# Rework of the TensorE waits that guard the PSUM bank shared by query projections and output projections

A Trainium2 kernel in raw Bass, reviewed for correctness before it was run.

## The reference

~~~python
import numpy as np
import jax
import jax.numpy as jnp
def _softmax(x, axis=-1):
    return jax.nn.softmax(x, axis=axis)
def _gelu(x):
    return jax.nn.gelu(x, approximate=True)
def _silu(x):
    return jax.nn.silu(x)
def _sigmoid(x):
    return jax.nn.sigmoid(x)
def _layernorm(x, axis=-1, eps=1e-05):
    m = jnp.mean(x, axis=axis, keepdims=True)
    v = jnp.var(x, axis=axis, keepdims=True)
    return (x - m) / jnp.sqrt(v + eps)
def _scatter_add(tgt, idx, src, axis=0):
    return tgt.at[idx].add(src)
def _segment_sum(src, seg, n):
    return jax.ops.segment_sum(src, seg, n)
kernel_name = 'mk_xattn_seq_d1_seqx_r4_e76003'
def setup_inputs(seed: int=0):
    np.random.seed(seed)
    _w = jnp.asarray
    def _rec_inputs():
        import jax
        import jax.numpy as jnp
        _rk = jax.random.key(seed)
        x = -0.0002928 + 1 * jax.random.normal(jax.random.fold_in(_rk, 1), (4, 1024, 256), jnp.float32)
        _lenS = 1024 - jax.random.randint(jax.random.fold_in(_rk, 7), (4,), 0, max(1, 1024 // 4) + 1, jnp.int32)
        _lenS2 = 64 - jax.random.randint(jax.random.fold_in(_rk, 8), (4,), 0, max(1, 64 // 4) + 1, jnp.int32)
        _ctx_1024P = jax.random.normal(jax.random.fold_in(_rk, 11), (4, 16, 256), jnp.float32)
        _ctx_1024c = jax.random.dirichlet(jax.random.fold_in(_rk, 511), 0.3 * jnp.ones((16,), jnp.float32), (4, 64))
        _ctx_1024t = jnp.einsum('bsk,bkd->bsd', _ctx_1024c, _ctx_1024P)
        _ctx_1024t = _ctx_1024t * jax.lax.rsqrt(jnp.mean(jnp.square(_ctx_1024t)) + 1e-12) * 0.953939
        ctx_1024 = -1.39393e-06 + 0.999914 * (_ctx_1024t + 0.3 * jax.random.normal(jax.random.fold_in(_rk, 611), (4, 64, 256), jnp.float32))
        _validS = jnp.arange(1024)[None, :] < _lenS[:, None]
        _validS2 = jnp.arange(64)[None, :] < _lenS2[:, None]
        _causal = jnp.tril(jnp.ones((1024, 1024), dtype=bool))
        mask_BxSxS2_ik1 = jnp.where(jnp.broadcast_to(_validS2[:, None, :], (4, 1024, 64)), 1, 0).astype(jnp.int32)
        return (x, ctx_1024, mask_BxSxS2_ik1)
    x, ctx_1024, mask_BxSxS2_ik1 = _rec_inputs()
    def _L0_xattn_setup():
        import jax, jax.numpy as jnp
        import numpy as np
        D_MODEL = 256
        NUM_HEADS = 16
        D_K = D_MODEL // NUM_HEADS
        LN_EPS = 1e-05
        def _split_heads(x):
            B, S, _ = x.shape
            return x.reshape(B, S, NUM_HEADS, D_K).transpose(0, 2, 1, 3)
        key = jax.random.key(seed)
        ks = jax.random.split(key, 16)
        B, SQ, SK = (2, 512, 512)
        s = 1.0 / np.sqrt(D_MODEL)
        inp = {'query': jax.random.normal(ks[0], (B, SQ, D_MODEL), jnp.float32), 'key': jax.random.normal(ks[1], (B, SK, D_MODEL), jnp.float32), 'value': jax.random.normal(ks[2], (B, SK, D_MODEL), jnp.float32), 'mask': jax.random.randint(ks[3], (B, SQ, SK), 0, 2, jnp.int32), 'w_q': jax.random.normal(ks[4], (D_MODEL, D_MODEL), jnp.float32) * s, 'b_q': jnp.zeros((D_MODEL,), jnp.float32), 'w_k': jax.random.normal(ks[5], (D_MODEL, D_MODEL), jnp.float32) * s, 'b_k': jnp.zeros((D_MODEL,), jnp.float32), 'w_v': jax.random.normal(ks[6], (D_MODEL, D_MODEL), jnp.float32) * s, 'b_v': jnp.zeros((D_MODEL,), jnp.float32), 'w_o': jax.random.normal(ks[7], (D_MODEL, D_MODEL), jnp.float32) * s, 'b_o': jnp.zeros((D_MODEL,), jnp.float32), 'ln_gamma': jnp.ones((D_MODEL,), jnp.float32), 'ln_beta': jnp.zeros((D_MODEL,), jnp.float32)}
        return inp
    _L0_xattn_all = _L0_xattn_setup()
    _L0_xattn_in = {k: v for k, v in _L0_xattn_all.items() if k in ('w_q', 'b_q', 'w_k', 'b_k', 'w_v', 'b_v', 'w_o', 'b_o', 'ln_gamma', 'ln_beta')}
    del _L0_xattn_all
    return {'x': x, 'ctx_1024': ctx_1024, 'mask_BxSxS2_ik1': mask_BxSxS2_ik1, 'L0_xattn_w_q': _L0_xattn_in['w_q'], 'L0_xattn_b_q': _L0_xattn_in['b_q'], 'L0_xattn_w_k': _L0_xattn_in['w_k'], 'L0_xattn_b_k': _L0_xattn_in['b_k'], 'L0_xattn_w_v': _L0_xattn_in['w_v'], 'L0_xattn_b_v': _L0_xattn_in['b_v'], 'L0_xattn_w_o': _L0_xattn_in['w_o'], 'L0_xattn_b_o': _L0_xattn_in['b_o'], 'L0_xattn_ln_gamma': _L0_xattn_in['ln_gamma'], 'L0_xattn_ln_beta': _L0_xattn_in['ln_beta']}
def reference(x, ctx_1024, mask_BxSxS2_ik1, L0_xattn_w_q, L0_xattn_b_q, L0_xattn_w_k, L0_xattn_b_k, L0_xattn_w_v, L0_xattn_b_v, L0_xattn_w_o, L0_xattn_b_o, L0_xattn_ln_gamma, L0_xattn_ln_beta):
    import jax
    import jax.numpy as jnp
    def _L0_xattn_ref(query, key, value, mask, w_q, b_q, w_k, b_k, w_v, b_v, w_o, b_o, ln_gamma, ln_beta):
        import jax, jax.numpy as jnp
        import numpy as np
        D_MODEL = 256
        NUM_HEADS = 16
        D_K = D_MODEL // NUM_HEADS
        LN_EPS = 1e-05
        def _split_heads(x):
            B, S, _ = x.shape
            return x.reshape(B, S, NUM_HEADS, D_K).transpose(0, 2, 1, 3)
        residual = query
        Q = _split_heads(jnp.einsum('bsd,ed->bse', query, w_q) + b_q)
        K = _split_heads(jnp.einsum('bsd,ed->bse', key, w_k) + b_k)
        V = _split_heads(jnp.einsum('bsd,ed->bse', value, w_v) + b_v)
        scores = jnp.einsum('bhqd,bhkd->bhqk', Q, K) / jnp.sqrt(jnp.float32(D_K))
        scores = jnp.where(mask[:, None, :, :] == 0, jnp.float32(-1000000000.0), scores)
        attn = jax.nn.softmax(scores, axis=-1)
        ctx = jnp.einsum('bhqk,bhkd->bhqd', attn, V)
        B, H, SQ, Dk = ctx.shape
        ctx = ctx.transpose(0, 2, 1, 3).reshape(B, SQ, D_MODEL)
        out = jnp.einsum('bsd,ed->bse', ctx, w_o) + b_o + residual
        mu = jnp.mean(out, axis=-1, keepdims=True)
        var = jnp.mean(jnp.square(out - mu), axis=-1, keepdims=True)
        out = (out - mu) * jax.lax.rsqrt(var + LN_EPS) * ln_gamma + ln_beta
        return out
    x = _L0_xattn_ref(x, ctx_1024, ctx_1024, mask_BxSxS2_ik1, L0_xattn_w_q, L0_xattn_b_q, L0_xattn_w_k, L0_xattn_b_k, L0_xattn_w_v, L0_xattn_b_v, L0_xattn_w_o, L0_xattn_b_o, L0_xattn_ln_gamma, L0_xattn_ln_beta)
    return x
_drawn_inputs = setup_inputs
def setup_inputs(seed=0):
    import zlib
    import numpy as np
    out = dict(_drawn_inputs(seed))
    spreads = {'L0_xattn_b_q': (0.0, 0.381),
     'L0_xattn_b_k': (0.0, 0.8),
     'L0_xattn_b_v': (0.0, 0.1),
     'L0_xattn_b_o': (0.0, 0.1),
     'L0_xattn_ln_gamma': (1.0, 0.2),
     'L0_xattn_ln_beta': (0.0, 0.1)}
    factors = {}
    for name, (base, spread) in spreads.items():
        noise = np.random.default_rng([zlib.crc32(name.encode()), seed]).standard_normal(out[name].shape)
        drawn = base * np.exp(spread * noise) if base else spread * noise
        out[name] = jnp.asarray(drawn.astype(out[name].dtype))
    for name, factor in factors.items():
        out[name] = (out[name] * factor).astype(out[name].dtype)
    return out
~~~

## The kernel before

This version deadlocked:

~~~text
DeadlockException: Deadlock detected!
simulate(): machine quiescent with 7 timeline(s) still parked — deadlock:
  core 0 I-105: parked on SemWait { wait: SyncWait { sync_type: semaphore, id: 128, ant_name: Some("qe_done"), wait_mode: sem_ge_imm, wait_value: Some(6), wait_reg: None }, receive_overhead_ns: 0 }
  core 0 I-1269: parked on SemWait { wait: SyncWait { sync_type: semaphore, id: 117, ant_name: Some("q_done"), wait_mode: sem_ge_imm, wait_value: Some(6), wait_reg: None }, receive_overhead_ns: 8 }
  core 0 I-1271: parked on DeviceAcquire { device: Engine { engine: Activation, component: WAIT_STAGE }, role: OTHER, parts: DeviceParts { mask: 65535, mode: 0 } }
  core 0 I-1273: parked on DeviceAcquire { device: Engine { engine: Activation, component: WAIT_STAGE }, role: OTHER, parts: DeviceParts { mask: 65535, mode: 0 } }
  core 0 I-1577: parked on SemWait { wait: SyncWait { sync_type: semaphore, id: 118, ant_name: Some("max_done"), wait_mode: sem_ge_imm, wait_value: Some(17), wait_reg: None }, receive_overhead_ns: 11 }
  core 0 I-2108: parked on SemWait { wait: SyncWait { sync_type: semaphore, id: 127, ant_name: Some("xh_done"), wait_mode: sem_ge_imm, wait_value: Some(5), wait_reg: None }, receive_overhead_ns: 8 }
  core 0 I-389: parked on SemWait { wait: SyncWait { sync_type: semaphore, id: 140, ant_name: Some("res_done"), wait_mode: sem_ge_imm, wait_value: Some(1), wait_reg: None }, receive_overhead_ns: 12 }
  Core 0: PE waits for DVE, DVE waits for PE.
[cut]
~~~

~~~python
from contextlib import ExitStack
import numpy as np
import concourse.bass as bass
from concourse import mybir
F32 = mybir.dt.float32
F32R = mybir.dt.float32r
I32 = mybir.dt.int32
ALU = mybir.AluOpType
ACT = mybir.ActivationFunctionType
AX_X = mybir.AxisListType.X
P = 128
BATCHES, QUERIES, KEYS, D = 4, 1024, 64, 256
HEADS = 16
DK = D // HEADS
CHUNK = 512
TILES = CHUNK // P
PER_BATCH = QUERIES // CHUNK
CHUNKS = BATCHES * PER_BATCH
PAIRS = HEADS // 2
QUADS = 4
PC = D // P
SCALE = float(DK) ** -0.5
BIG = 2.0 ** 100
EPS = 1e-5
NQ, NM = 3, 4
BLOCKS = CHUNK // 32
IDENT, PAIR_BLOCK, HALF_BLOCK = 0, P, P + 2
SELECT = HALF_BLOCK + 4
ONES = SELECT + 4
CONSTS = ONES + 32
def build(nc, xT, x, maskT, ctxT, wq, wk, wv, wo, bias_cols, bias_rows, consts, out):
    with ExitStack() as ctx:
        def sb(name, shape, dt=F32):
            return ctx.enter_context(nc.sbuf_tensor(name, shape, dt))
        def bank(name, n=1):
            return ctx.enter_context(nc.psum_tensor(name, [P, n, 512], F32))
        def sem(name):
            return ctx.enter_context(nc.semaphore(name))
        con = sb("con", [P, CONSTS])
        bcol = sb("bcol", [P, 4])
        brow = sb("brow", [P, 4, D])
        ctx_t = sb("ctx_t", [P, PC, BATCHES + 1, KEYS])
        wq_sb = sb("wq_sb", [P, PC, D])
        wk_sb = sb("wk_sb", [P, PC, D])
        wv_sb = sb("wv_sb", [P, PC, D])
        wo_sb = sb("wo_sb", [P, PC, D])
        wq_h = sb("wq_h", [P, PC, D], F32R)
        wq_l = sb("wq_l", [P, PC, D], F32R)
        both_id = sb("both_id", [P, 2, KEYS], F32R)
        select = sb("select", [P, 2, 2, KEYS], F32R)
        kt = sb("kt", [P, 2, BATCHES, KEYS])
        k_pair = sb("k_pair", [P, BATCHES, 2, 2, KEYS])
        k_half = sb("k_half", [P, 2, 2, 2, 4, KEYS], F32R)
        v_bd = sb("v_bd", [P, BATCHES, PAIRS, 32])
        xt_sb = sb("xt_sb", [P, 2, PC, CHUNK])
        xt_h = sb("xt_h", [P, 2, PC, CHUNK], F32R)
        xt_l = sb("xt_l", [P, 2, PC, CHUNK], F32R)
        m_sb = sb("m_sb", [P, 2, CHUNK], I32)
        mask = sb("mask", [P, NM, CHUNK], F32R)
        q_sb = sb("q_sb", [P, NQ, 2, CHUNK])
        q_mask = sb("q_mask", [P, 2, 2, 2, CHUNK], F32R)
        nmax = sb("nmax", [P, 2, TILES, P])
        neg = sb("neg", [P, 2, CHUNK], F32R)
        probs = sb("probs", [P, 2, QUADS, CHUNK])
        den_t = sb("den_t", [P, BLOCKS, 32])
        rec_t = sb("rec_t", [P, BLOCKS, 2])
        rec = sb("rec", [P, CHUNK])
        cn = sb("cn", [P, 2, 2, CHUNK])
        x_sb = sb("x_sb", [P, 3, TILES, D])
        res = sb("res", [P, 2, TILES, D])
        stat = sb("stat", [P, 2, TILES, 6])
        mv = sb("mv", [P, 2, TILES, 2])
        veps = sb("veps", [P, 2, TILES])
        rstd = sb("rstd", [P, 2, TILES])
        nmean = sb("nmean", [P, 2, TILES])
        shift = sb("shift", [P, 2, TILES])
        half_neg = sb("half_neg", [P, TILES])
        y = sb("y", [P, 2, TILES, D])
        ps_s = bank("ps_s", 4)
        ps_c = bank("ps_c")
        ps_d = bank("ps_d")
        ps_w = bank("ps_w", 2)
        in_con, in_ctx, in_wk, in_wq, in_wv, in_wo, in_rows, in_bias = (sem(n) for n in (
            "in_con", "in_ctx", "in_wk", "in_wq", "in_wv", "in_wo", "in_rows", "in_bias"))
        in_xt = [sem(f"in_xt{i}") for i in range(2)]
        in_mask = [sem(f"in_mask{i}") for i in range(2)]
        in_x = [sem(f"in_x{i}") for i in range(3)]
        k_done, v_done, q_done, max_done, turn_done = (sem(n) for n in (
            "k_done", "v_done", "q_done", "max_done", "turn_done"))
        s_done, pv_done, pd_done, o_done = sem("s_done"), sem("pv_done"), sem("pd_done"), sem("o_done")
        wqh_done, const_done, kid_done, xh_done, qe_done = (sem(n) for n in (
            "wqh_done", "const_done", "kid_done", "xh_done", "qe_done"))
        e_done, neg_done, y_done = sem("e_done"), sem("neg_done"), sem("y_done")
        wql_done, kt_done, vbd_done, nm_done = (sem(n) for n in ("wql_done", "kt_done", "vbd_done", "nm_done"))
        dent_done, rect_done, rec_done, cn_done = (sem(n) for n in ("dent_done", "rect_done", "rec_done", "cn_done"))
        res_done, bn_done, mv_done = sem("res_done"), sem("bn_done"), sem("mv_done")
        last_gam_done, last_bet_done = sem("last_gam_done"), sem("last_bet_done")
        fill_done, khalf_done, kpair_done, xl_done, mask_done, xb_done = (sem(n) for n in (
            "fill_done", "khalf_done", "kpair_done", "xl_done", "mask_done", "xb_done"))
        ln_done, gam_done, bet_done = sem("ln_done"), sem("gam_done"), sem("bet_done")
        mk_in = [sem(f"mk_in{i}") for i in range(2)]
        q_in = [[sem(f"q_in{j}_{i}") for i in range(2)] for j in range(2)]
        stored = [sem(f"stored{i}") for i in range(2)]
        LAST = CHUNKS - 1
        GROUPS = 2 * CHUNKS
        HALVES = 2 * TILES
        def rows(half):
            return slice(64 * half, 64 * half + 64)
        def quad_rows(quad):
            return slice(32 * quad, 32 * quad + 32)
        def query_bank(c, j):
            return ps_s[:, j] if c == 0 else ps_s[:, 0] if (c, j) == (1, 0) else ps_w[:, 0]
        def max_bank(c, i):
            return ps_s[:, 2 + i % 2] if c == 0 else ps_w[:, 1]
        def value_bank(b):
            return (ps_c, ps_d)[b // 2]
        def out_bank(c, i):
            n = 2 * c + i - (2 * LAST - 3)
            return ps_w[:, n % 2 if n >= 0 else 0]
        def y_of(c):
            return xt_sb[:, c % 2].rearrange("p a (t d) -> p (a t) d", d=D) if c == LAST else y[:, c % 2]
        def new_batch(step):
            return step // 2 + 1 if step % 2 == 0 and step // 2 + 1 < BATCHES else None
        block = ctx.enter_context(nc.Block())
        @block.sync
        def _(sp):
            def load_xt(c):
                if c >= 2:
                    sp.wait_ge(xl_done, c - 1)
                    sp.wait_ge(xh_done, c - 1)
                sp.dma_start(xt_sb[:, c % 2], xT[c]).then_inc(in_xt[c % 2], 16)
            def load_mask(c):
                if c >= 2:
                    sp.wait_ge(mask_done, c - 1)
                sp.dma_start(m_sb[:, c % 2], maskT[c].unsqueeze(0).to_broadcast([2, KEYS, CHUNK])
                             ).then_inc(in_mask[c % 2], 16)
            def load_x(c):
                if c >= 3:
                    sp.wait_ge(res_done, 2 * (c - 2))
                sp.dma_start(x_sb[:, c % 3], x[c]).then_inc(in_x[c % 3], 16)
            def copy_mask(c):
                sp.wait_ge(mask_done, c + 1)
                if c >= 2:
                    sp.wait_ge(max_done, HALVES * (c - 1))
                for half in range(2):
                    other = rows(1 - half)
                    sp.dma_start(q_mask[other, c % 2, half].bitcast(F32),
                                 mask[other, c % NM].bitcast(F32).unsqueeze(1).to_broadcast([64, 2, CHUNK])
                                 ).then_inc(mk_in[c % 2], 16)
            def copy_queries(c, j):
                sp.wait_ge(qe_done, 2 * c + j + 1)
                if c >= 2:
                    sp.wait_ge(max_done, HALVES * (c - 1))
                for half in range(2):
                    sp.dma_start(q_mask[rows(half), c % 2, half, j].bitcast(F32), q_sb[rows(half), c % NQ, j]
                                 ).then_inc(q_in[j][c % 2], 16)
            def store(c):
                sp.wait_ge(bet_done, 2 * (c + 1))
                sp.dma_start(out[c], y_of(c)).then_inc(stored[c % 2], 16)
            def store_half(c, i):
                if (c, i) == (LAST - 1, 0):
                    sp.wait_ge(bet_done, 2 * c + 1)
                elif c == LAST - 1:
                    sp.wait_ge(last_bet_done, 1)
                else:
                    sp.wait_ge(last_bet_done, 1 + 2 * (i + 1))
                two = slice(2 * i, 2 * i + 2)
                sp.dma_start(out[c, :, two], y_of(c)[:, two]).then_inc(stored[c % 2], 16)
            sp.dma_start(wq_sb[:], wq).then_inc(in_wq, 16)
            load_xt(0)
            load_mask(0)
            load_xt(1)
            sp.dma_start(wv_sb[:], wv).then_inc(in_wv, 16)
            load_mask(1)
            sp.dma_start(brow[:], bias_rows.to_broadcast([P, 4, D])).then_inc(in_rows, 16)
            copy_mask(0)
            load_mask(2)
            load_xt(2)
            copy_queries(0, 0)
            copy_mask(1)
            copy_queries(0, 1)
            load_xt(3)
            load_mask(3)
            sp.dma_start(wo_sb[:], wo).then_inc(in_wo, 16)
            load_x(0)
            copy_queries(1, 0)
            copy_queries(1, 1)
            load_x(1)
            load_x(2)
            for s in range(CHUNKS):
                if s + 4 < CHUNKS:
                    load_xt(s + 4)
                    load_mask(s + 4)
                if s + 2 < CHUNKS:
                    copy_mask(s + 2)
                if s >= 2 and s + 1 < CHUNKS:
                    load_x(s + 1)
                if s >= 3:
                    store(s - 3)
                if s + 2 < CHUNKS:
                    copy_queries(s + 2, 0)
                    copy_queries(s + 2, 1)
            store(LAST - 2)
            for c, i in ((LAST - 1, 1), (LAST - 1, 0), (LAST, 0), (LAST, 1)):
                store_half(c, i)
            for c in (LAST - 1, LAST):
                sp.wait_ge(stored[c % 2], 16 * (c // 2 + 2))
        @block.tensor
        def _(pe):
            def project_keys():
                pe.wait_ge(in_ctx, 16)
                pe.wait_ge(in_wk, 16)
                for j in range(2):
                    for d in range(PC):
                        mm = pe.matmul(ps_w[:, 1, j * 256:j * 256 + 256], wk_sb[:, d, j * P:(j + 1) * P],
                                       ctx_t[:, d, 0:BATCHES], start=d == 0, stop=d == PC - 1)
                mm.then_inc(k_done, 1)
            def project_values(b):
                if b == 0:
                    pe.wait_ge(in_wv, 16)
                for d in range(PC):
                    mm = pe.matmul(value_bank(b)[:, 0, (b % 2) * 256:(b % 2) * 256 + 256],
                                   ctx_t[:, d, b:b + 2].rearrange("p b k -> p (b k)"), wv_sb[:, d],
                                   start=d == 0, stop=d == PC - 1)
                mm.then_inc(v_done, 1)
            def project_queries(c, j, part=range(PC)):
                if 0 in part:
                    pe.wait_ge(xh_done, c + 1)
                    if (c, j) == (0, 0):
                        pe.wait_ge(wqh_done, 1)
                        pe.wait_ge(wql_done, 1)
                    if (c, j) == (1, 0):
                        pe.wait_ge(qe_done, 1)
                    elif 2 <= c <= 3:
                        pe.wait_ge(qe_done, 2 * c + j)
                    if c >= 3 or (c, j) == (2, 1):
                        n = 2 * c + j - 5
                        if n >= 0:
                            pe.wait_ge(res_done, n + 1)
                    pe.wait_ge(xl_done, c + 1)
                for d in part:
                    for w, a in ((wq_h, xt_h), (wq_l, xt_h), (wq_h, xt_l)):
                        mm = pe.matmul(query_bank(c, j), w[:, d, j * P:(j + 1) * P], a[:, c % 2, d],
                                       start=d == 0 and w is wq_h and a is xt_h,
                                       stop=d == PC - 1 and a is xt_l)
                if PC - 1 in part:
                    mm.then_inc(q_done, 1)
            def max_scores(c, i):
                j, t = divmod(i, TILES)
                b = c // PER_BATCH
                if i == 0:
                    pe.wait_ge(mk_in[c % 2], 16 * 2 * (c // 2 + 1))
                    pe.wait_ge(khalf_done, 4 * (b + 1))
                    pe.wait_ge(kid_done, 2 if b == 0 else 4)
                if t == 0:
                    pe.wait_ge(q_in[j][c % 2], 16 * 2 * (c // 2 + 1))
                if c == 0:
                    if i >= 2:
                        pe.wait_ge(nm_done, i - 1)
                elif i == 0:
                    pe.wait_ge(neg_done, c)
                else:
                    pe.wait_ge(nm_done, HALVES * c + i)
                for half in range(2):
                    mm = pe.matmul(max_bank(c, i)[:, half * 256:half * 256 + 256],
                                   q_mask[:, c % 2, half, j, t * P:(t + 1) * P],
                                   k_half[:, b % 2, half, j].rearrange("p h k -> p (h k)"),
                                   start=True, stop=True)
                mm.then_inc(max_done, 1)
            def turn_max(c):
                pe.wait_ge(nm_done, HALVES * (c + 1))
                if c == 0:
                    pe.wait_ge(in_con, 16)
                    pe.wait_ge(kt_done, 2)
                for t in range(TILES):
                    mm = pe.transpose(ps_w[:, 1, t * P:(t + 1) * P], nmax[:, c % 2, t], con[:, IDENT:IDENT + P])
                mm.then_inc(turn_done, 1)
            def scores(c, j):
                g = 2 * c + j
                b = c // PER_BATCH
                if g == 0:
                    pe.wait_ge(qe_done, 3)
                    pe.wait_ge(nm_done, HALVES)
                    pe.wait_ge(const_done, 2)
                    pe.wait_ge(kpair_done, 2)
                else:
                    pe.wait_ge(qe_done, g + 1)
                    pe.wait_ge(e_done, QUADS * g)
                for quad in range(QUADS):
                    r = quad_rows(quad)
                    pe.matmul(ps_s[:, quad], k_pair[r, b, j].rearrange("p h k -> p (h k)"), q_sb[r, c % NQ, j],
                              start=True, stop=False)
                pe.wait_ge(mask_done, c + 1)
                for quad in range(QUADS):
                    r = rows(quad % 2)
                    pe.matmul(ps_s[:, quad], both_id[r].rearrange("p h k -> p (h k)"), mask[r, c % NM],
                              start=False, stop=False)
                pe.wait_ge(neg_done, c + 1)
                for quad in range(QUADS):
                    r = slice(32 * quad, 32 * quad + 4)
                    pe.matmul(ps_s[:, quad], select[r, j].rearrange("p h k -> p (h k)"), neg[r, c % 2],
                              start=False, stop=True).then_inc(s_done, 1)
            def values(c, j):
                g = 2 * c + j
                b = c // PER_BATCH
                if g == 0:
                    pe.wait_ge(vbd_done, 5)
                else:
                    pe.wait_ge(cn_done, g)
                for quad in range(QUADS):
                    pe.wait_ge(e_done, QUADS * g + quad + 1)
                    mm = pe.matmul(ps_c[quad_rows(quad), 0], v_bd[:, b, QUADS * j + quad], probs[:, g % 2, quad],
                                   start=True, stop=True)
                mm.then_inc(pv_done, 1)
                for quad in range(QUADS):
                    mm = pe.matmul(ps_d[quad_rows(quad), 0], con[:, ONES:ONES + 32], probs[:, g % 2, quad],
                                   start=True, stop=True)
                mm.then_inc(pd_done, 1)
            def output(c, i, t):
                if t == 0:
                    if (c, i) == (0, 0):
                        pe.wait_ge(in_wo, 16)
                    pe.wait_ge(cn_done, 2 * (c + 1))
                    n = 2 * c + i
                    if n + 5 < GROUPS:
                        pe.wait_ge(qe_done, n + 6)
                    elif n == 2 * LAST - 3:
                        pe.wait_ge(res_done, n)
                    elif n == 2 * LAST - 2:
                        pe.wait_ge(neg_done, CHUNKS)
                    else:
                        pe.wait_ge(res_done, n if n < 2 * LAST - 2 else n - 1)
                for j in range(PC):
                    mm = pe.matmul(out_bank(c, i)[:, t * 256:t * 256 + 256],
                                   cn[:, c % 2, j, (2 * i + t) * P:(2 * i + t + 1) * P], wo_sb[:, j],
                                   start=j == 0, stop=j == PC - 1)
                if t == 1:
                    mm.then_inc(o_done, 1)
            project_keys()
            project_queries(0, 0)
            project_queries(0, 1)
            project_values(0)
            project_values(1)
            max_scores(0, 0)
            project_values(2)
            max_scores(0, 1)
            project_values(3)
            max_scores(0, 2)
            for j in range(2):
                for d in range(PC):
                    project_queries(1, j, (d,))
                    max_scores(0, 3 + 2 * j + d)
            max_scores(0, 7)
            turn_max(0)
            for s in range(CHUNKS):
                front, ahead = s + 1, s + 2
                scores(s, 0)
                if front < CHUNKS:
                    max_scores(front, 0)
                if s >= 2:
                    output(s - 2, 1, 0)
                if front < CHUNKS:
                    max_scores(front, 1)
                if s >= 2:
                    output(s - 2, 1, 1)
                if front < CHUNKS:
                    max_scores(front, 2)
                if s >= 1:
                    values(s - 1, 1)
                if front < CHUNKS:
                    max_scores(front, 3)
                if ahead < CHUNKS:
                    project_queries(ahead, 0)
                scores(s, 1)
                if front < CHUNKS:
                    max_scores(front, 4)
                if s >= 1:
                    output(s - 1, 0, 0)
                if front < CHUNKS:
                    max_scores(front, 5)
                if s >= 1:
                    output(s - 1, 0, 1)
                if front < CHUNKS:
                    max_scores(front, 6)
                values(s, 0)
                if front < CHUNKS:
                    max_scores(front, 7)
                if ahead < CHUNKS:
                    project_queries(ahead, 1)
                if front < CHUNKS:
                    turn_max(front)
            for t in range(2):
                output(LAST - 1, 1, t)
            values(LAST, 1)
            for i in range(2):
                for t in range(2):
                    output(LAST, i, t)
        @block.scalar
        def _(act):
            def high_x(c):
                act.wait_ge(in_xt[c % 2], 16 * (c // 2 + 1))
                if c >= 2:
                    act.wait_ge(q_done, 2 * (c - 1))
                act.activation(xt_h[:, c % 2], xt_sb[:, c % 2], ACT.Copy).then_inc(xh_done, 1)
            def queries_out(c, j):
                act.wait_ge(q_done, 2 * c + j + 1)
                if c >= NQ:
                    act.wait_ge(s_done, PAIRS * (c - NQ + 1))
                    act.wait_ge(max_done, HALVES * (c - NQ + 1))
                act.activation(q_sb[:, c % NQ, j], query_bank(c, j), ACT.Identity,
                               bias=bcol[:, j:j + 1]).then_inc(qe_done, 1)
            def identity_rows(slot):
                for half in range(2):
                    other = rows(1 - half)
                    act.activation(k_half[other, slot, half].rearrange("p j h k -> p (j h) k"),
                                   con[other, IDENT + 64 * (1 - half):IDENT + 64 * (1 - half) + KEYS].unsqueeze(1)
                                   .to_broadcast([64, 8, KEYS]), ACT.Copy).then_inc(kid_done, 1)
            def exponentials(c, j):
                g = 2 * c + j
                if g >= 2:
                    act.wait_ge(pd_done, g - 1)
                for quad in range(QUADS):
                    act.wait_ge(s_done, QUADS * g + quad + 1)
                    act.activation(probs[:, g % 2, quad], ps_s[:, quad], ACT.Exp).then_inc(e_done, 1)
            def negative_max(c):
                act.wait_ge(turn_done, c + 1)
                if c >= 2:
                    act.wait_ge(s_done, PAIRS * (c - 1))
                act.activation(neg[:, c % 2], ps_w[:, 1], ACT.Copy).then_inc(neg_done, 1)
            def normalised(c, order=range(TILES)):
                act.wait_ge(ln_done, 4 * (c + 1))
                if c >= 2:
                    act.wait_ge(stored[c % 2], 16 * (c // 2))
                for t in order:
                    act.activation(y[:, c % 2, t], res[:, c % 2, t], ACT.Identity, bias=shift[:, c % 2, t:t + 1],
                                   scale=rstd[:, c % 2, t:t + 1]).then_inc(y_done, 1)
            act.dma_start(wk_sb[:], wk).then_inc(in_wk, 16)
            act.dma_start(ctx_t[:], ctxT).then_inc(in_ctx, 16)
            act.dma_start(con[:], consts).then_inc(in_con, 16)
            act.dma_start(bcol[:], bias_cols).then_inc(in_bias, 16)
            act.wait_ge(in_wq, 16)
            act.activation(wq_h[:], wq_sb[:], ACT.Copy).then_inc(wqh_done, 1)
            high_x(0)
            act.wait_ge(in_con, 16)
            identity_rows(0)
            act.wait_ge(in_bias, 16)
            queries_out(0, 0)
            high_x(1)
            queries_out(0, 1)
            for h in range(2):
                act.activation(both_id[rows(h)], con[rows(h), IDENT + 64 * h:IDENT + 64 * h + KEYS].unsqueeze(1)
                               .to_broadcast([64, 2, KEYS]), ACT.Copy).then_inc(const_done, 1)
            act.activation(select[:].rearrange("p j h k -> p (j h) k"),
                           con[:, SELECT:SELECT + 4].unsqueeze(2).to_broadcast([P, 4, KEYS]),
                           ACT.Copy).then_inc(const_done, 1)
            queries_out(1, 0)
            high_x(2)
            queries_out(1, 1)
            negative_max(0)
            for s in range(CHUNKS):
                exponentials(s, 0)
                if s + 3 < CHUNKS:
                    high_x(s + 3)
                if s + 2 < CHUNKS:
                    queries_out(s + 2, 0)
                if s == 0:
                    identity_rows(1)
                if s == LAST:
                    normalised(s - 2)
                exponentials(s, 1)
                if 2 <= s < LAST:
                    normalised(s - 2)
                if s + 2 < CHUNKS:
                    queries_out(s + 2, 1)
                if s + 1 < CHUNKS:
                    negative_max(s + 1)
            normalised(LAST - 1, (2, 3, 0, 1))
        @block.vector
        def _(dve):
            def low_x(c):
                dve.wait_ge(xh_done, c + 1)
                dve.tensor_tensor(xt_l[:, c % 2], xt_sb[:, c % 2], xt_h[:, c % 2].bitcast(F32),
                                  ALU.subtract).then_inc(xl_done, 1)
            def first_half_keys():
                dve.wait_ge(kt_done, 2)
                for j in range(2):
                    for half in range(2):
                        r = rows(half)
                        dve.tensor_tensor(k_half[r, 0, half, j],
                                          kt[r, j, 0].unsqueeze(1).to_broadcast([64, 4, KEYS]),
                                          con[r, HALF_BLOCK:HALF_BLOCK + 4].unsqueeze(2).to_broadcast([64, 4, KEYS]),
                                          ALU.mult).then_inc(khalf_done, 1)
            def maxima(c, i):
                j, t = divmod(i, TILES)
                dve.wait_ge(max_done, HALVES * c + i + 1)
                if c >= 2:
                    dve.wait_ge(turn_done, c - 1)
                elif (c, i) == (0, 0):
                    dve.wait_ge(fill_done, 1)
                dve.tensor_reduce(nmax[:, c % 2, t].rearrange("p (q r) -> p q r", r=32)[:, :, 2 * j:2 * j + 2],
                                  max_bank(c, i).rearrange("p (q h k) -> p q h k", h=2, k=KEYS),
                                  AX_X, ALU.max, negate=True).then_inc(nm_done, 1)
            def value_blocks():
                dve.wait_ge(v_done, BATCHES)
                dve.wait_ge(fill_done, 3)
                dve.wait_ge(in_rows, 16)
                for h, b, n, first in ((0, 0, 2, 0), (0, 2, 2, 2), (1, 0, 2, 1), (1, 2, 1, 3), (1, 3, 1, 0)):
                    r, e = rows(h), slice(16 * h, 16 * h + 16)
                    dve.tensor_tensor(
                        v_bd[r, first:first + n, :, e],
                        value_bank(b)[r, 0].rearrange("k (b p e) -> k b p e", b=2, e=32)[:, b % 2:b % 2 + n, :, e],
                        brow[r, 0].rearrange("k (p e) -> k p e", e=32)[:, :, e].unsqueeze(1)
                        .to_broadcast([64, n, PAIRS, 16]), ALU.add).then_inc(vbd_done, 1)
            def divide(c, j):
                g = 2 * c + j
                dve.wait_ge(pd_done, g + 1)
                dve.transpose(den_t[:].rearrange("p b r -> p (b r)"), ps_d[:, 0]).then_inc(dent_done, 1)
                dve.wait_ge(dent_done, g + 1)
                dve.reciprocal(rec_t[:], den_t[:, :, 0:2]).then_inc(rect_done, 1)
                dve.wait_ge(rect_done, g + 1)
                if g >= 1:
                    dve.wait_ge(cn_done, g)
                dve.transpose(rec[:], rec_t[:].rearrange("p b h -> p (b h)").unsqueeze(2)
                              .to_broadcast([P, 2 * BLOCKS, DK])).then_inc(rec_done, 1)
                dve.wait_ge(rec_done, g + 1)
                dve.wait_ge(pv_done, g + 1)
                if c >= 2:
                    dve.wait_ge(o_done, 2 * (c - 1))
                dve.tensor_tensor(cn[:, c % 2, j], ps_c[:, 0], rec[:], ALU.mult).then_inc(cn_done, 1)
            def residual(c, i):
                dve.wait_ge(o_done, 2 * c + i + 1)
                dve.wait_ge(xb_done, c + 1)
                if c >= 2:
                    dve.wait_ge(y_done, TILES * (c - 1))
                two = slice(2 * i, 2 * i + 2)
                dve.tensor_tensor(res[:, c % 2, two], out_bank(c, i).rearrange("p (t d) -> p t d", t=2),
                                  x_sb[:, c % 3, two], ALU.add).then_inc(res_done, 1)
            def moments(c, i):
                n = 2 * c + i + 1
                dve.wait_ge(res_done, n)
                if c >= 2:
                    dve.wait_ge(ln_done, 4 * (c - 1))
                for t in (2 * i, 2 * i + 1):
                    dve.bn_stats(stat[:, c % 2, t], res[:, c % 2, t]).then_inc(bn_done, 1)
                dve.wait_ge(bn_done, 2 * n)
                for t in (2 * i, 2 * i + 1):
                    dve.bn_aggr(mv[:, c % 2, t], stat[:, c % 2, t]).then_inc(mv_done, 1)
            def affine():
                c, two = LAST - 1, slice(2, 4)
                dve.wait_ge(y_done, TILES * c + 2)
                dve.tensor_tensor(y[:, c % 2, two], y[:, c % 2, two], brow[:, 2].unsqueeze(1).to_broadcast([P, 2, D]),
                                  ALU.mult).then_inc(last_gam_done, 1)
                dve.wait_ge(last_gam_done, 1)
                dve.tensor_tensor(y[:, c % 2, two], y[:, c % 2, two], brow[:, 3].unsqueeze(1).to_broadcast([P, 2, D]),
                                  ALU.add).then_inc(last_bet_done, 1)
            def centred(i):
                c = LAST
                dve.wait_ge(mv_done, TILES * c + 2 * i + 2)
                for t in (2 * i, 2 * i + 1):
                    dve.scalar_tensor_tensor(y_of(c)[:, t], res[:, c % 2, t], mv[:, c % 2, t, 0:1], brow[:, 2],
                                             ALU.subtract, ALU.mult).then_inc(last_gam_done, 1)
            def scaled(i):
                c = LAST
                dve.wait_ge(ln_done, 4 * c + 2 * (i + 1))
                dve.wait_ge(last_gam_done, 1 + 2 * (i + 1))
                for t in (2 * i, 2 * i + 1):
                    dve.scalar_tensor_tensor(y_of(c)[:, t], y_of(c)[:, t], rstd[:, c % 2, t:t + 1], brow[:, 3],
                                             ALU.mult, ALU.add).then_inc(last_bet_done, 1)
            dve.wait_ge(wqh_done, 1)
            dve.tensor_tensor(wq_l[:], wq_sb[:], wq_h[:].bitcast(F32), ALU.subtract).then_inc(wql_done, 1)
            low_x(0)
            dve.wait_ge(k_done, 1)
            dve.wait_ge(in_con, 16)
            dve.wait_ge(in_bias, 16)
            for j in range(2):
                dve.tensor_scalar(kt[:, j], ps_w[:, 1, j * 256:j * 256 + 256].rearrange("p (b k) -> p b k", k=KEYS),
                                  bcol[:, 2 + j:3 + j], SCALE, ALU.add, ALU.mult).then_inc(kt_done, 1)
            first_half_keys()
            low_x(1)
            for i in range(HALVES):
                maxima(0, i)
            value_blocks()
            for s in range(CHUNKS):
                front = s + 1
                if front < CHUNKS:
                    maxima(front, 0)
                    maxima(front, 1)
                if s >= 2:
                    residual(s - 2, 1)
                if front < CHUNKS:
                    maxima(front, 2)
                if s >= 2:
                    moments(s - 2, 1)
                if front < CHUNKS:
                    maxima(front, 3)
                if s >= 1:
                    divide(s - 1, 1)
                if front < CHUNKS:
                    maxima(front, 4)
                    maxima(front, 5)
                if s >= 1:
                    residual(s - 1, 0)
                if front < CHUNKS:
                    maxima(front, 6)
                if s >= 1:
                    moments(s - 1, 0)
                if front < CHUNKS:
                    maxima(front, 7)
                divide(s, 0)
            residual(LAST - 1, 1)
            moments(LAST - 1, 1)
            divide(LAST, 1)
            affine()
            dve.wait_ge(xl_done, CHUNKS)
            residual(LAST, 0)
            moments(LAST, 0)
            centred(0)
            residual(LAST, 1)
            moments(LAST, 1)
            scaled(0)
            centred(1)
            scaled(1)
        @block.gpsimd
        def _(pool):
            def low_x(c):
                pool.wait_ge(xh_done, c + 1)
                pool.wait_ge(xl_done, c)
                pool.wait_ge(q_done, 2 * (c - 1))
                pool.tensor_tensor(xt_l[:, c % 2], xt_sb[:, c % 2], xt_h[:, c % 2].bitcast(F32),
                                   ALU.subtract).then_inc(xl_done, 1)
            def mask_values(c):
                pool.wait_ge(in_mask[c % 2], 16 * (c // 2 + 1))
                if c >= NM:
                    pool.wait_ge(s_done, PAIRS * (c - NM + 1))
                    pool.wait_ge(max_done, HALVES * (c - NM + 1))
                pool.tensor_scalar(mask[:, c % NM], m_sb[:, c % 2], 0.0, -BIG,
                                   ALU.is_equal, ALU.mult).then_inc(mask_done, 1)
            def half_keys(b):
                if b >= 2:
                    pool.wait_ge(max_done, HALVES * PER_BATCH * (b - 1))
                pool.wait_ge(xl_done, 2 * b + 1)
                for half in range(2):
                    r = rows(half)
                    pool.wait_ge(khalf_done, 4 * b + 2 * half)
                    for j in range(2):
                        pool.tensor_tensor(k_half[r, b % 2, half, j],
                                           kt[r, j, b].unsqueeze(1).to_broadcast([64, 4, KEYS]),
                                           con[r, HALF_BLOCK:HALF_BLOCK + 4].unsqueeze(2).to_broadcast([64, 4, KEYS]),
                                           ALU.mult).then_inc(khalf_done, 1)
                pool.wait_ge(khalf_done, 4 * (b + 1))
            def pair_keys(j):
                pool.tensor_tensor(k_pair[:, :, j], kt[:, j].unsqueeze(2).to_broadcast([P, BATCHES, 2, KEYS]),
                                   con[:, PAIR_BLOCK:PAIR_BLOCK + 2].unsqueeze(1).unsqueeze(3)
                                   .to_broadcast([P, BATCHES, 2, KEYS]), ALU.mult).then_inc(kpair_done, 1)
            def with_bias(c):
                pool.wait_ge(in_x[c % 3], 16 * (c // 3 + 1))
                pool.tensor_tensor(x_sb[:, c % 3], x_sb[:, c % 3],
                                   brow[:, 1].unsqueeze(1).to_broadcast([P, TILES, D]), ALU.add).then_inc(xb_done, 1)
            def deviations(c):
                i = c % 2
                pool.wait_ge(mv_done, TILES * (c + 1))
                if c >= 2:
                    pool.wait_ge(y_done, TILES * (c - 1))
                pool.tensor_scalar(veps[:, i], mv[:, i, :, 1], EPS, 1.0, ALU.add, ALU.mult).then_inc(ln_done, 1)
                pool.tensor_scalar(nmean[:, i], mv[:, i, :, 0], -1.0, 0.0, ALU.mult, ALU.add).then_inc(ln_done, 1)
                pool.wait_ge(ln_done, 4 * c + 2)
                pool.tensor_tensor(rstd[:, i], veps[:, i], half_neg[:], ALU.pow).then_inc(ln_done, 1)
                pool.wait_ge(ln_done, 4 * c + 3)
                pool.tensor_tensor(shift[:, i], nmean[:, i], rstd[:, i], ALU.mult).then_inc(ln_done, 1)
            def last_deviations(k):
                c, two = LAST, slice(2 * k, 2 * k + 2)
                i = c % 2
                pool.wait_ge(mv_done, TILES * c + 2 * k + 2)
                pool.tensor_scalar(veps[:, i, two], mv[:, i, two, 1], EPS, 1.0, ALU.add, ALU.mult).then_inc(ln_done, 1)
                pool.wait_ge(ln_done, 4 * c + 2 * k + 1)
                pool.tensor_tensor(rstd[:, i, two], veps[:, i, two], half_neg[:, two], ALU.pow).then_inc(ln_done, 1)
            def affine(c, i):
                two = slice(2 * i, 2 * i + 2)
                pool.wait_ge(y_done, TILES * (c + 1) if c == LAST - 1 else TILES * c + 2 * i + 2)
                pool.tensor_tensor(y[:, c % 2, two], y[:, c % 2, two], brow[:, 2].unsqueeze(1).to_broadcast([P, 2, D]),
                                   ALU.mult).then_inc(gam_done, 1)
                pool.wait_ge(gam_done, 2 * c + i + 1)
                pool.tensor_tensor(y[:, c % 2, two], y[:, c % 2, two], brow[:, 3].unsqueeze(1).to_broadcast([P, 2, D]),
                                   ALU.add).then_inc(bet_done, 1)
            pool.memset(nmax[:], 0.0).then_inc(fill_done, 1)
            pool.memset(v_bd[:], 0.0).then_inc(fill_done, 1)
            pool.memset(half_neg[:], -0.5).then_inc(fill_done, 1)
            mask_values(0)
            mask_values(1)
            pool.wait_ge(in_con, 16)
            pool.wait_ge(kt_done, 2)
            pair_keys(0)
            pair_keys(1)
            mask_values(2)
            low_x(2)
            pool.wait_ge(in_rows, 16)
            pool.wait_ge(fill_done, 3)
            for s in range(CHUNKS):
                if s >= 3:
                    affine(s - 3, 0)
                    affine(s - 3, 1)
                if s + 3 < CHUNKS:
                    low_x(s + 3)
                if new_batch(s):
                    half_keys(new_batch(s))
                if s >= 2:
                    deviations(s - 2)
                with_bias(s)
                if s + 3 < CHUNKS:
                    mask_values(s + 3)
            affine(LAST - 2, 0)
            affine(LAST - 2, 1)
            deviations(LAST - 1)
            affine(LAST - 1, 0)
            last_deviations(0)
            last_deviations(1)
def kernel(x, ctx_1024, mask_BxSxS2_ik1, L0_xattn_w_q, L0_xattn_b_q, L0_xattn_w_k, L0_xattn_b_k, L0_xattn_w_v,
           L0_xattn_b_v, L0_xattn_w_o, L0_xattn_b_o, L0_xattn_ln_gamma, L0_xattn_ln_beta):
    import concourse.bacc as bacc
    from concourse.bass_utils import run_bass_kernel_spmd
    x, ctx, mask = (np.asarray(a) for a in (x, ctx_1024, mask_BxSxS2_ik1))
    def weight(w):
        return np.ascontiguousarray(np.asarray(w).T.reshape(PC, P, D).transpose(1, 0, 2))
    chunks = x.reshape(CHUNKS, CHUNK, D)
    consts = np.zeros((P, CONSTS), np.float32)
    row = np.arange(P)
    consts[row, IDENT + row] = 1
    for h in range(2):
        consts[row, PAIR_BLOCK + h] = row % 32 // DK == h
    consts[row, HALF_BLOCK + row % 64 // DK] = 1
    consts[row, ONES + row // 64] = 1
    for j in range(2):
        for h in range(2):
            for quad in range(QUADS):
                consts[32 * quad + 2 * j + h, SELECT + 2 * j + h] = 1
    arrays = {
        "xT": np.ascontiguousarray(chunks.transpose(0, 2, 1).reshape(CHUNKS, PC, P, CHUNK).transpose(0, 2, 1, 3)),
        "x": np.ascontiguousarray(chunks.reshape(CHUNKS, TILES, P, D).transpose(0, 2, 1, 3)),
        "maskT": np.ascontiguousarray(mask.reshape(CHUNKS, CHUNK, KEYS).transpose(0, 2, 1)),
        "ctxT": np.ascontiguousarray(
            ctx[[*range(BATCHES), 0]].transpose(2, 0, 1).reshape(PC, P, BATCHES + 1, KEYS).transpose(1, 0, 2, 3)),
        "wq": weight(L0_xattn_w_q), "wk": weight(L0_xattn_w_k),
        "wv": weight(L0_xattn_w_v), "wo": weight(L0_xattn_w_o),
        "bias_cols": np.ascontiguousarray(np.concatenate(
            [np.asarray(b).reshape(PC, P).T for b in (L0_xattn_b_q, L0_xattn_b_k)], axis=1)),
        "bias_rows": np.stack([np.asarray(b) for b in (
            L0_xattn_b_v, L0_xattn_b_o, L0_xattn_ln_gamma, L0_xattn_ln_beta)])[None],
        "consts": consts,
    }
    nc = bacc.Bacc("TRN2", target_bir_lowering=False, num_devices=1)
    args = [nc.dram_tensor(n, a.shape, mybir.dt.from_np(a.dtype), kind="ExternalInput").ap()
            for n, a in arrays.items()]
    out = nc.dram_tensor("out", (CHUNKS, P, TILES, D), F32, kind="ExternalOutput").ap()
    build(nc, *args, out)
    r = run_bass_kernel_spmd(nc, [arrays], core_ids=[0])
    return r.results[0]["out"].transpose(0, 2, 1, 3).reshape(BATCHES, QUERIES, D)
~~~

## The change

The change makes the TensorE waits match the order in which query projections and output projections take turns in `ps_w[:, 0]`. Projections up to group 6 follow another projection and wait for ScalarE to copy that one out (`qe_done`). Later projections follow an output tile and wait for VectorE's residual add (`res_done`). Each output waits for the projection issued just before it, and the last outputs, which have no projection between them, wait on residuals or on the final `neg_done`.

~~~diff
--- before.py
+++ after.py
@@ -230,14 +230,12 @@
                         pe.wait_ge(wqh_done, 1)
                         pe.wait_ge(wql_done, 1)
                     if (c, j) == (1, 0):
                         pe.wait_ge(qe_done, 1)
-                    elif 2 <= c <= 3:
+                    elif c >= 2 and 2 * c + j < 7:
                         pe.wait_ge(qe_done, 2 * c + j)
-                    if c >= 3 or (c, j) == (2, 1):
-                        n = 2 * c + j - 5
-                        if n >= 0:
-                            pe.wait_ge(res_done, n + 1)
+                    elif c >= 2:
+                        pe.wait_ge(res_done, 2 * c + j - 6)
                     pe.wait_ge(xl_done, c + 1)
                 for d in part:
                     for w, a in ((wq_h, xt_h), (wq_l, xt_h), (wq_h, xt_l)):
                         mm = pe.matmul(query_bank(c, j), w[:, d, j * P:(j + 1) * P], a[:, c % 2, d],
@@ -321,16 +319,16 @@
                     if (c, i) == (0, 0):
                         pe.wait_ge(in_wo, 16)
                     pe.wait_ge(cn_done, 2 * (c + 1))
                     n = 2 * c + i
-                    if n + 5 < GROUPS:
-                        pe.wait_ge(qe_done, n + 6)
-                    elif n == 2 * LAST - 3:
+                    if n + 6 < GROUPS:
+                        pe.wait_ge(qe_done, n + 7)
+                    elif n < 2 * LAST - 2:
                         pe.wait_ge(res_done, n)
                     elif n == 2 * LAST - 2:
                         pe.wait_ge(neg_done, CHUNKS)
                     else:
-                        pe.wait_ge(res_done, n if n < 2 * LAST - 2 else n - 1)
+                        pe.wait_ge(res_done, n - 1)
                 for j in range(PC):
                     mm = pe.matmul(out_bank(c, i)[:, t * 256:t * 256 + 256],
                                    cn[:, c % 2, j, (2 * i + t) * P:(2 * i + t + 1) * P], wo_sb[:, j],
                                    start=j == 0, stop=j == PC - 1)
~~~

## The check

The check is the build for the chip, then a run in the instruction-level simulator with its race detector on. The run must end, and the outputs must be finite and agree with the reference within bounds. The ways it can end:

A. it passes
B. a data race: two accesses to the same memory (SBUF, PSUM or DRAM) that nothing orders, a PSUM bank conflict among them
C. a semaphore race: a wait that different increments can meet, or an increment or clear that is not ordered with a wait and can change what the wait sees
D. deadlock or hang: instructions wait on each other for ever, whether the build finds the cycle, the simulator stops, or the run times out
E. NaN or inf turns up in an output or on the way
F. wrong values: finite, but they differ from the reference by more than the check allows
G. a read of memory that was never written or still holds another tile's data, or an access out of bounds
H. the build refuses the kernel: no space, an operand or instruction that the hardware rules do not allow, or a check of the builder such as low-precision accumulation
I. the chip stops the program with an error

## The review, before the run

**Bank `ps_w[:, 0]`.** This is the changed area. Write a projection as m = 2c+j and an output as n = 2c+i. From the TensorE loop, the bank is used in this order:
- m3, m4, m5, m6, n0, m7
- n1, m8, n2, m9, and so on to n8, m15
- n9, n10, n11, n13, n15

n12 and n14 go to `ps_w[:, 1]`.

**Projections.**
- m4, m5 and m6 follow m3, m4 and m5. They take `pe.wait_ge(qe_done, 2 * c + j)`, which is 4, 5 and 6, and these are exact.
- m7 follows n0 and `res_done` must be 1; `2 * c + j - 6` gives 1.
- m8 follows n1 and gets 2. m15 follows n8 and gets 9. All match.
- m3 is the first user of the bank and needs no wait.

**Outputs.**
- n0 follows m6 and needs `qe_done` 7. n9 follows m15 and needs 16. `n + 7` under `n + 6 < GROUPS` gives both.
- n10 and n11 need `res_done` 10 and 11, and `n < 2 * LAST - 2` supplies n.
- n12 enters bank 1 after `turn_max(7)` and waits `neg_done` 8.
- n13, n14 and n15 reuse the banks of n11, n12 and n13. They need 12, 13 and 14, which is `n - 1`.

**Deadlock.** The old wait asked for `res_done` 1 at m5, before any output had been issued. Each new wait was checked for a producer that can run first:
- m(2s+4) needs `residual(s-2, 1)`. VectorE runs it after `maxima(s+1, 1)`, and its output precedes m(2s+4) on TensorE.
- m(2s+5) needs `residual(s-1, 0)`, whose output is earlier in the same TensorE trip. That residual needs `divide(s-1, 1)`, fed by `values(s-1, 1)` earlier in the trip, and `with_bias(s-1)` from the GpSimd trip before.
- n(2s-2) needs `queries_out(s+2, 0)`. ScalarE issues it before `exponentials(s, 1)`, and its projection is already behind TensorE.
- n(2s-3) needs `queries_out(s+1, 1)` from the previous ScalarE trip.
- `normalised(s-2)` stands before `queries_out(s+2, 1)`. It needs `moments(s-2, 1)`, fed by outputs early in trip s, so no cycle closes.
- At s = 7, `normalised(5)` precedes `exponentials(7, 1)`. It needs output (5,1), which TensorE issues before `scores(7, 1)`.
- The sync queue's `load_x(s+1)` and `store(s-3)` wait only on work that needs nothing later in that queue.

**Other PSUM banks.** `ps_w[:, 1]` is ordered by `kt_done`, `nm_done` and `neg_done`, and for n14 by `res_done`. `ps_s` is ordered by `e_done`, and `ps_c` and `ps_d` by `vbd_done` and then `cn_done`. Output halves t=0 and t=1 run back to back within their bank, with no projection between them.

**SBUF reuse.**
- `q_sb` has three slots, guarded by `s_done` and `max_done` at 8(c-2).
- `mask` has four slots, guarded at 8(c-3).
- `probs` waits `pd_done` g-1, `cn` waits `o_done`, and `res` waits `y_done`.
- `xt_sb` as the last output tile is guarded by `dve.wait_ge(xl_done, CHUNKS)`.

**Semaphores.** `xl_done` and `khalf_done` have two writers each, and GpSimd waits for the earlier counts before adding. The final `stored` target is 80 for each parity: three full stores plus two halves. `last_bet_done` reaches 5 and `bet_done` reaches 13, as the stores ask.

**Least trusted place.** `pe.wait_ge(const_done, 2)` covers the two `both_id` writes but not the third increment, from `select`. The same `scores(0, 0)` also waits `qe_done` 3 and later `neg_done` 1. Both come from ScalarE instructions behind `select`. The Trainium skill's PSUM page calls the ScalarE queue strict FIFO, so the read is ordered. The deadlocked run had already passed this point: its VectorE had moved on to `max_done` 17.

**Numerics and reads.** The change touches no data path. `nmax` and `v_bd` are filled before use, masked scores go to -2^100 and exp gives 0. The rounded maximum is shared by numerator and denominator.

Chances: A 88%, B 4%, C 1%, D 4%, E 0.5%, F 1.5%, G 0.5%, H 0.4%, I 0.1%.
Forecast: A

## The result

The version passed the check. It also gave the right result on a Trainium2 chip.

## Why

**The earlier stop.** The deadlocked version had TensorE parked on `res_done` 1. In `project_queries(2, 1)`, n was 2·2+1−5 = 0, so `pe.wait_ge(res_done, n + 1)` asked for 1. That call is near the end of TensorE's trip s=0.

Only `residual(0, 0)` gives that count. It needs `output(0, 0)`, which TensorE issues in trip s=1, after the wait.

VectorE was parked on `max_done` 17. This is `maxima(2, 0)`, since HALVES·2+0+1 = 17, and it stands in VectorE's trip s=1 ahead of `residual(0, 0)`. Its producer `max_scores(2, 0)` is also in TensorE's trip s=1. Each engine therefore waited for the other.

**Projections into `ps_w[:, 0]`.** Number projections m = 2c+j and outputs n = 2c+i. TensorE uses the bank as m3, m4, m5, m6, n0, m7, n1, m8, and so on to n8, m15.
- Projections m4 to m6 follow another projection. `elif c >= 2 and 2 * c + j < 7:` makes them wait for `qe_done` m.
- From m7 on, the previous user is n = m−7. `pe.wait_ge(res_done, 2 * c + j - 6)` asks for exactly that residual.

VectorE runs the residuals in the order of n, so the count identifies the tile. Asking for one more would make m7 wait for n1, which TensorE issues a trip later. That would deadlock again (not run).

**Outputs into the same bank.** Output n, up to n9, follows projection n+6, and `pe.wait_ge(qe_done, n + 7)` waits until ScalarE has copied it out. The old line asked for `n + 6`, one projection short. The deadlock came before any output ran, so that slip was never reached.

For even n up to 8, a reading of the code finds no other order. For n0, `scores(1, 1)` has waited for `e_done` 12, which `exponentials(1, 0)` gives, and ScalarE runs `queries_out(3, 0)` after that. With `n + 6`, output n0 could overwrite m6 while ScalarE still reads it (not run).

For odd n up to 9 there is a second guard. Earlier in the same trip s, `scores(s, 0)` and `max_scores(s + 1, 0)` both wait for `negative_max(s)`, which ScalarE runs after the `queries_out` in question. The `res_done` waits of m7 to m15 are similarly backed by the `nm_done` waits of `max_scores(front, 3)` and `max_scores(front, 7)`. The matching residual precedes `maxima(front, 2)` and `maxima(front, 6)` on VectorE.

**The tail.** n9 waits for `qe_done` 16, the copy of m15. n10 and n11 wait for `res_done` 10 and 11. n12 takes `ps_w[:, 1]` after `neg_done` 8. n13, n14 and n15 reuse the banks of n11, n12 and n13, and `pe.wait_ge(res_done, n - 1)` gives 12, 13 and 14.

**`select`.** `pe.wait_ge(const_done, 2)` does not count its write. The wait for `qe_done` 3 in `scores(0, 0)` covers it, because `queries_out(1, 0)` follows the `select` activation on ScalarE.

**What is not settled.** No run leaves one of the new waits out. The pass and the old deadlock agree with the counts, but which waits are strictly needed rests on reading the code.

## On a chip

The run on a Trainium2 chip gave the right result. The check's race detector counts PSUM bank conflicts that nothing orders among data races, and the version passed it. The Trainium skill's PSUM page says that two engines on one bank and quadrant at once raise an error and can corrupt data, reads against reads included. How many chip runs were made is not shown.

## The review in hindsight

The review was right. The deciding step was writing out the bank's order, "m3, m4, m5, m6, n0, m7", and matching every wait to the previous user with numbers. It then checked that each producer can run before the wait: "m(2s+5) needs `residual(s-1, 0)`, whose output is earlier in the same TensorE trip". That is the property which the deadlocked version lacked at m5.

It also closed the `const_done` doubt with a line of code instead of leaving it as a suspicion.

One passage is thin. "`ps_s` is ordered by `e_done`" skips the first use, where `ps_s` passes from the early projections and maxima to `scores(0, 0)`. There `qe_done` 3 and `nm_done` 8 order it, not `e_done`. The code is safe and the change does not touch it.

## What to carry to other kernels

When several producers take turns in one PSUM bank, write the issuing engine's order of use as a list. Each wait should name the consumer of the entry just before it. Then check that this consumer does not depend on work that the waiting engine issues after the wait: a count too high can close a cycle, as the earlier version did, and a count too low can leave a bank open to overwriting. Recheck the first and last entries separately, because the kind of predecessor changes there.
